# Multimodal token embedding, causal linear attention, then gated low-rank mixture softmax attention

A Trainium2 kernel in raw Bass, and a series of changes to it. Each change is traced through the code, then its result is given.

After an embedding block fills `hid`, the attention block runs eight groups of four samples through a linear layer and then a mixture layer, sixteen group positions in all. `run_iterations` unrolls the edges of each layer and loops the middle in `Fori` bodies of two iterations, and each engine walks the same step list, emitting only the steps it owns. The Tensor engine fills PSUM banks guarded by `fill`, which waits for the event of the bank's last occupant; Scalar and Vector drain them, Pool does small arithmetic, and the sync queue repacks the three-part q and k through DRAM scratch into `pack`. Order between engines comes from `Event` semaphores whose wait values are computed from iteration, shift and index.

## The inputs

The reference program's inputs, by name, type and shape:

~~~text
x: float32 [32, 3, 96, 96]
x_txt: int32 [32, 77]
L0_tok_ln1_g: float32 [768]
L0_tok_ln1_b: float32 [768]
L0_tok_W_proj: float32 [768, 256]
L0_tok_b_proj: float32 [256]
L0_tok_ln2_g: float32 [256]
L0_tok_ln2_b: float32 [256]
L0_tok_cls_token: float32 [1, 1, 256]
L0_tok_pos_emb: float32 [1, 37, 256]
L0_txt_coeff_weight: float32 [50257, 4]
L0_txt_base_embed_weight: float32 [4, 256]
L0_txt_lang_bias: float32 [4, 256]
L0_attn_wq: float32 [256, 256]
L0_attn_wk: float32 [256, 256]
L0_attn_wv: float32 [256, 256]
L0_attn_wo: float32 [256, 256]
L0_ffn_gw1: float32 [64, 256]
L0_ffn_gb1: float32 [64]
L0_ffn_gw2: float32 [8, 64]
L0_ffn_gb2: float32 [8]
L0_ffn_qWm: float32 [256, 256]
L0_ffn_qU: float32 [8, 256, 16]
L0_ffn_qS: float32 [8, 16]
L0_ffn_qV: float32 [8, 16, 256]
L0_ffn_qb: float32 [256]
L0_ffn_kWm: float32 [256, 256]
L0_ffn_kU: float32 [8, 256, 16]
L0_ffn_kS: float32 [8, 16]
L0_ffn_kV: float32 [8, 16, 256]
L0_ffn_kb: float32 [256]
L0_ffn_vWm: float32 [256, 256]
L0_ffn_vU: float32 [8, 256, 16]
L0_ffn_vS: float32 [8, 16]
L0_ffn_vV: float32 [8, 16, 256]
L0_ffn_vb: float32 [256]
L0_ffn_oWm: float32 [256, 256]
L0_ffn_oU: float32 [8, 256, 16]
L0_ffn_oS: float32 [8, 16]
L0_ffn_oV: float32 [8, 16, 256]
L0_ffn_ob: float32 [256]
~~~

## The kernel

This version passes the check below. Parts that the changes do not touch are left out, as marked.

~~~python
from contextlib import ExitStack
import concourse.bass as bass
from concourse import mybir
F32 = mybir.dt.float32
BF16 = mybir.dt.bfloat16
I32 = mybir.dt.int32
U32 = mybir.dt.uint32
ALU = mybir.AluOpType
ACT = mybir.ActivationFunctionType
AX = mybir.AxisListType
B = 32
D = 256
KC = D // 128
HEADS, HD = 16, 16
HALF_HEADS = HEADS // 2
PATCH, CH, SIDE = 16, 3, 96
GRID = SIDE // PATCH
NP = GRID * GRID
PD = CH * PATCH * PATCH
PCH = PD // 128
TXT = 77
IMG = NP + 1
T = TXT + IMG
G = 4
GT = G * T
NG = B // G
NB = 4
GATHER_P = 112
GATHER_N = B * TXT // GATHER_P
E, R, GH = 8, 16, 64
ER = E * R
VW = 32
LN_EPS = 1e-5
DEN_EPS = 1e-6
Q_SCALE = HD ** -0.5
PROJ = ("q", "k", "v", "o")
PARTS = 3
ROWS = 6 * HD
class Event:
    def __init__(self, sem, per_group=1, unit=1, first=0, bias=0):
        self.sem, self.per_group, self.unit, self.first, self.bias = sem, per_group, unit, first, bias
    def of(self, it, shift):
        return self
    def wait(self, eng, it, shift, n, alone=None):
        j, base = it
        done = self.per_group * (base + shift - self.first) + n + 1
        v = self.unit * done + self.bias
        if j is None:
            if done > 0:
                eng.wait_ge(self.sem, v)
            return
        assert v > 0
        eng.wait_ge(self.sem, j * (2 * self.unit * self.per_group) + v)
        if alone is not None:
            eng.sem_inc(alone, 1)
class LayerEvent:
    def __init__(self, linear, mixture, per_group):
        self.events = (Event(linear, per_group), Event(mixture, per_group, first=NG))
    def of(self, it, shift):
        return self.events[is_mixture(it, shift)]
    def wait(self, eng, it, shift, n, alone=None):
        self.of(it, shift).wait(eng, it, shift, n, alone)
class ParityEvent:
    def __init__(self, sems, per_group):
        self.sems, self.per_group = sems, per_group
    def sem(self, it, shift):
        return self.sems[(it[1] + shift) % 2]
    def wait(self, eng, it, shift):
        j, base = it
        v = 16 * self.per_group * ((base + shift) // 2 + 1)
        if j is not None or v > 0:
            eng.wait_ge(self.sem(it, shift), v if j is None else j * (16 * self.per_group) + v)
def is_mixture(it, shift):
    return it[1] + shift >= NG
def sample(it, shift, s):
    j, base = it
    b = G * (base + shift - NG * is_mixture(it, shift)) + s
    return b if j is None else j * (2 * G) + b
def span(it, shift, n=G):
    b = sample(it, shift, 0)
    return slice(b, b + n) if isinstance(b, int) else bass.ds(b, n)
def slot(tensor, r):
    return r if tensor == 0 else PARTS - 1 - r
def run_iterations(eng, body):
    body((None, -2))
    body((None, -1))
    for first in (0, NG):
        with eng.Fori(0, (NG - 2) // 2) as j:
            body((j, first))
            body((j, first + 1))
        body((None, first + NG - 2))
        body((None, first + NG - 1))
def steps_of(it):
    found = []
    for name, *args in LINEAR_STEPS if it[1] < NG - 2 else MIXTURE_STEPS:
        if name == "S":
            shift = 1 if args[0] == G else 0
        elif name.endswith("+"):
            name, shift = name[:-1], 1
            if not is_mixture(it, shift):
                continue
        else:
            shift = GROUP_OF[name]
        group = it[1] + shift
        if it[0] is None and group >= 2 * NG or name in MIXTURE_ONLY and not is_mixture(it, shift):
            continue
        found.append((name, args, shift, it[0] is not None or group >= 0))
    return found
def embed(nc, ctx, A, k):
    with ExitStack() as c:
        def sb(name, shape, dt=F32):
            return c.enter_context(nc.sbuf_tensor(name, shape, dt))
        def sem(name):
            return c.enter_context(nc.semaphore(name))
        HB = B // 2
        PR = HB * GRID
# ... lines 117 to 157 left out
        psX = [c.enter_context(nc.psum_tensor(f"psX{n}", [128, 512], F32)) for n in range(4)]
        psY = [c.enter_context(nc.psum_tensor(f"psY{n}", [128, 512], F32)) for n in range(2)]
        psW = [c.enter_context(nc.psum_tensor(f"psW{n}", [128, 512], F32)) for n in range(2)]
        tok = nc.dram_tensor("tok_scratch", (B, IMG, D), F32).ap()
# ... lines 162 to 194 left out
        NCT = -(-GATHER_N // G)
        with nc.Block() as block:
            @block.sync
            def _(sp):
                for h in range(2):
                    for ch in range(CH):
                        sp.dma_start(ximg[h][:, ch].rearrange("p y x -> p (y x)"),
                                     A["x"][h * HB:(h + 1) * HB, ch].rearrange("b (h y) x -> b h (y x)", h=GRID)
                                     ).then_inc(x_loaded[h], 16)
                for ch in range(CH):
                    sp.dma_start(wraw[:, 2 * ch:2 * ch + 2],
                                 A["tok_W_proj"].rearrange("(h p c) e -> c p h e", c=CH, h=2)[ch]
                                 ).then_inc(tokw_loaded, 16)
                for t, name in ((g1, "tok_ln1_g"), (b1, "tok_ln1_b")):
                    sp.dma_start(t[:].rearrange("p (c h) -> p c h", c=CH),
                                 A[name].rearrange("(h p c) -> p c h", c=CH, h=2),
                                 allow_slow_non_contiguous=True).then_inc(tokw_loaded, 16)
                for t, name in ((bproj, "tok_b_proj"), (g2, "tok_ln2_g"), (b2, "tok_ln2_b")):
                    sp.dma_start(t[:], A[name].partition_broadcast(PR)).then_inc(tokc_loaded, 16)
                patch_pos = A["tok_pos_emb"][0, 1:IMG].rearrange("(h w) e -> h w e", h=GRID)
                sp.dma_start(pos[:], patch_pos.unsqueeze(0).broadcast_to([HB, GRID, GRID, D])
                             ).then_inc(tokc_loaded, 16)
                sp.dma_start(cls[:, 0], A["tok_cls_token"][0, 0].partition_broadcast(B)).then_inc(cls_loaded, 16)
                sp.dma_start(cls[:, 1], A["tok_pos_emb"][0, 0].partition_broadcast(B)).then_inc(cls_loaded, 16)
                sp.wait_ge(cls_ready, 1)
                sp.dma_start(tok[:, 0], cls_out[:]).then_inc(tok_stored, 16)
                for h in range(2):
                    sp.wait_ge(z_ready, h + 1)
                    sp.dma_start(tok[h * HB:(h + 1) * HB, 1:].rearrange("b (h w) e -> b h (w e)", h=GRID),
                                 y[:].rearrange("p w e -> p (w e)")).then_inc(tok_stored, 16)
                    sp.wait_ge(tok_stored, 16 * (h + 2))
                    sp.dma_start(k["hid"][TXT:T, h * HB:(h + 1) * HB],
                                 tok[h * HB:(h + 1) * HB].rearrange("b n e -> n b e")).then_inc(tok_loaded, 16)
                sp.wait_ge(tok_loaded, 32)
            @block.scalar
# ... lines 230 to 299 left out
            def _(pool):
                pool.dma_start(idx[:], A["x_txt"].rearrange("b t -> (b t)").rearrange("(p n) -> p n", p=GATHER_P)
                               ).then_inc(idx_loaded, 16)
                nc.gpsimd.memset(nhalf[:], -0.5).then_inc(const_ready, 1)
                nc.gpsimd.memset(lang[:], 0.0).then_inc(const_ready, 1)
                nc.gpsimd.memset(bscale[:], 0.1).then_inc(const_ready, 1)
                nc.gpsimd.memset(k["ident"][:], 0.0).then_inc(const_ready, 1)
                pool.wait_ge(const_ready, 4)
                nc.gpsimd.affine_select(out=k["ident"][:], in_=k["ident"][:], compare_op=ALU.not_equal, fill=1.0,
                                        base=0, pattern=[[-1, 128]], channel_multiplier=1).then_inc(const_ready, 1)
                nc.gpsimd.affine_select(out=bscale[:], in_=bscale[:], compare_op=ALU.is_ge, fill=float(D) ** 0.5,
                                        base=-NB, pattern=[[0, 1]], channel_multiplier=1).then_inc(const_ready, 1)
                pool.wait_ge(idx_loaded, 16)
                for n in range(GATHER_N):
                    nc.gpsimd.indirect_dma_start(
                        coef[:, n], None, A["txt_coeff_weight"],
                        bass.IndirectOffsetOnAxis(ap=idx[:, n:n + 1], axis=0)).then_inc(gathered, 16)
                nc.gpsimd.memset(k["mask"][:], 1.0).then_inc(const_ready, 1)
                nc.gpsimd.memset(k["lneps_half"][:], -0.5).then_inc(const_ready, 1)
                nc.gpsimd.memset(coefT[:], 1.0).then_inc(const_ready, 1)
                nc.gpsimd.memset(k["h1"][:], 1.0).then_inc(const_ready, 1)
                pool.wait_ge(const_ready, 10)
                nc.gpsimd.affine_select(out=k["mask"][0:TXT, 0:TXT], in_=k["mask"][0:TXT, 0:TXT],
                                        compare_op=ALU.is_ge, fill=0.0, base=0, pattern=[[1, TXT]],
                                        channel_multiplier=-1).then_inc(const_ready, 1)
                nc.gpsimd.affine_select(out=k["mask"][:, TXT:T], in_=k["mask"][:, TXT:T],
                                        compare_op=ALU.is_ge, fill=0.0, base=TXT, pattern=[[1, IMG]],
                                        channel_multiplier=-1).then_inc(const_ready, 1)
                pool.wait_ge(const_ready, 12)
                nc.gpsimd.affine_select(out=k["mask"][:, TXT:T], in_=k["mask"][:, TXT:T],
                                        compare_op=ALU.is_ge, fill=0.0, base=-TXT, pattern=[[0, IMG]],
                                        channel_multiplier=1).then_inc(const_ready, 1)
                nc.gpsimd.iota(k["iota"][:], pattern=[[1, E]], base=0, channel_multiplier=0).then_inc(const_ready, 1)
                pool.wait_ge(const_ready, 14)
                nc.gpsimd.tensor_copy(k["iotaf"][:], k["iota"][:]).then_inc(const_ready, 1)
                for p in range(2):
                    nc.gpsimd.memset(k[f"v_ext{p}"][:], 0.0).then_inc(const_ready, 1)
                pool.wait_ge(const_ready, 17)
                for p in range(2):
                    nc.gpsimd.memset(k[f"v_ext{p}"][:, :, :, HD:HD + 1], 1.0).then_inc(const_ready, 1)
                pool.wait_ge(const_ready, 19)
                for h in range(2):
                    pool.wait_ge(pst, 19 * h + 19)
                    nc.gpsimd.tensor_tensor(prs[:, h], pve[:, h], nhalf[:], ALU.pow).then_inc(prs_ready, 1)
                for h in range(2):
                    pool.wait_ge(yst, 13 * h + 13)
                    nc.gpsimd.tensor_tensor(yrs[:], yve[:], nhalf[:], ALU.pow).then_inc(yrs_ready, 1)
            @block.vector
            def _(dve):
                def patch_stats(h):
# ... lines 350 to 359 left out
                    dve.wait_ge(pst, 19 * h + 18)
                    nc.vector.tensor_scalar(pve[:, h], pmv[:, h, :, 1], LN_EPS, None, ALU.add).then_inc(pst, 1)
                def patch_norm(h, ws=range(GRID)):
                    dve.wait_ge(prs_ready, h + 1)
# ... lines 364 to 389 left out
                for h in range(2):
# ... lines 391 to 403 left out
                    dve.wait_ge(yst, 13 * h + 12)
                    nc.vector.tensor_scalar(yve[:], ymv[:, :, 1], LN_EPS, None, ALU.add).then_inc(yst, 1)
                    dve.wait_ge(yrs_ready, h + 1)
                    for w in range(GRID):
# ... lines 408 to 430 left out
                dve.wait_ge(base_ready, 1)
                nc.vector.tensor_scalar(base5[:], base5[:], bscale[:, 0:1], None, ALU.mult).then_inc(base_ready, 1)
                cT = coefT[0:NB].rearrange("q (p n) -> q n p", n=GATHER_N)
                for m in range(NCT):
# ... lines 435 to 507 left out
                pe.wait_ge(ct_ready, NCT)
                pe.wait_ge(base_ready, 2)
                pe.wait_ge(y_ready, 2 * GRID)
                for n in range(B // 2):
                    if n >= 2:
                        pe.wait_ge(txt_ready, n - 1)
                    for i in range(2):
                        b = 2 * n + i
                        mm = nc.tensor.matmul(psY[n % 2][0:TXT, i * D:(i + 1) * D],
                                              coefT[:, b * TXT:(b + 1) * TXT], base5[:], start=True, stop=True)
                    mm.then_inc(txt_filled, 1)
LINEAR_STEPS = (
    ("LN",), ("AV", 0), ("V", 0), ("TN", 0), ("S", 1), ("LNX",), ("TC", 0), ("XT",), ("OUT", 0),
    ("AV", 1), ("QK", 0), ("TN", 1), ("S", 2), ("TC", 1), ("QK", 1), ("OUT", 1), ("P", 0),
    ("AV", 2), ("QK", 2), ("TN", 2), ("S", 3), ("D", 0), ("TC", 2), ("QK", 3), ("OUT", 2), ("P", 1),
    ("AV", 3), ("S", 4), ("TN", 3), ("PACK", 0), ("V", 1), ("D", 1), ("TC", 3), ("OUT", 3), ("PACK", 1),
)
MIXTURE_STEPS = (
    ("LN",), ("HB",), ("AV", 0), ("V", 0), ("TN", 0), ("D+", 1), ("S", 1), ("LNX",), ("TC", 0), ("OV", 0), ("XT",),
    ("PACK+", 1), ("OUT", 0),
    ("AV", 1), ("G", 0), ("TN", 1), ("S", 2), ("G", 1), ("TC", 1), ("V", 1), ("OV", 1), ("M", 0), ("OUT", 1),
    ("AV", 2), ("G", 2), ("XV", 0), ("TN", 2), ("S", 3), ("M", 1), ("TC", 2), ("XV", 1), ("OV", 2), ("M", 2),
    ("OUT", 2),
    ("M", 3), ("AV", 3), ("QK", 0), ("TN", 3), ("MT",), ("QK", 1), ("TC", 3), ("XV", 2), ("P", 0), ("OV", 3),
    ("QK", 2), ("D", 0), ("OUT", 3), ("PACK", 0), ("QK", 3), ("S", 4), ("P", 1), ("STORE",),
)
GROUP_OF = dict(LN=2, LNX=2, XT=2, QK=2, P=2, D=2, PACK=2, G=2, XV=2, V=1, M=1, MT=1, HB=1,
                AV=0, TN=0, TC=0, OV=0, OUT=0, STORE=0)
MIXTURE_ONLY = ("HB", "G", "XV", "M", "MT", "OV", "STORE")
def attention(nc, A, k, out):
    with ExitStack() as c:
        def sb(name, shape, dt=F32):
            return c.enter_context(nc.sbuf_tensor(f"a_{name}", shape, dt))
        def psum(name, shape):
            return c.enter_context(nc.psum_tensor(f"a_{name}", shape, F32))
        def sem(name):
            return c.enter_context(nc.semaphore(f"a_{name}"))
        def event(name, per_group=1, unit=1, first=0, bias=0):
            return Event(sem(name), per_group, unit, first, bias)
        def layer_event(name, per_group):
            return LayerEvent(sem(f"{name}_lin"), sem(f"{name}_mix"), per_group)
# ... lines 549 to 589 left out
        scratch = [[nc.dram_tensor(f"{n}_scratch{p}", (PARTS, HD, HALF_HEADS, KC, GT), BF16).ap()
# ... lines 591 to 611 left out
        def mixture_event(name, per_group=1, unit=1):
            return event(name, per_group, unit, NG)
# ... lines 614 to 624 left out
        def pair(p):
            return psS[0:T, 2 * p:2 * p + 2, 0:GT].rearrange("p a (h t) -> p a h t", h=G)
        def buffer(it, sh):
            return (it[1] + sh) % 2
        class Ring:
            def __init__(self):
                self.turn = 1
            def take(self):
                self.turn = 1 - self.turn
                return self.turn
        def body_of(part, ring=None):
            def body(it):
                for name, args, sh, live in steps_of(it):
                    if name in part:
                        part[name](it, sh, live, *args)
                    elif ring is not None and name in USES_RING:
                        for _ in range(USES_RING[name]):
                            ring.take()
            return body
        USES_RING = dict(XT=KC, QK=1, V=1, MT=1, G=1, XV=1)
        with nc.Block() as block:
            @block.tensor
            def _(pe):
                occupant = {}
                ring = Ring()
                def fill(it, bank, event_, shift, n):
                    if bank in occupant:
                        ev, sh, m = occupant[bank]
                        ev.wait(pe, it, sh, m)
                    occupant[bank] = (event_, shift, n)
                def next_a(it, event_, shift, n):
                    a = ring.take()
                    fill(it, ("A", a), event_, shift, n)
                    return psA[a]
                def accumulate(ps, *products):
                    for n, (lhsT, rhs) in enumerate(products):
                        mm = nc.tensor.matmul(ps, lhsT, rhs, start=(n == 0), stop=(n == len(products) - 1))
                    return mm
                def XT(it, sh, live):
                    for kc in range(KC):
                        ps = next_a(it, xnT_ready, sh, kc)
# ... lines 666 to 672 left out
                        mm.then_inc(xt_filled.sem, 1)
                def QK(it, sh, live, n):
                    mix = is_mixture(it, sh)
                    ps = next_a(it, qx_ready if mix else qk_relu, sh, n)
# ... lines 677 to 685 left out
                    if mix:
                        if cc == 0:
                            xvs_ready.wait(pe, it, sh, tensor)
                        products.append((k["uT_" + name][:, cols], xvs[tensor][:]))
                    accumulate(ps[:, 0:GT], *products).then_inc(qk_filled.sem, 1)
                def V(it, sh, live, n):
                    mix = is_mixture(it, sh)
# ... lines 693 to 713 left out
                def S(it, sh, live, s):
                    s %= G
                    mix = is_mixture(it, sh)
                    for p in range(2):
                        fill(it, ("S", p), probs_ready, sh, 2 * s + p)
                        if not live:
                            continue
                        if s == 0 and p == 0:
                            if mix:
                                mpacked.wait(pe, it, sh, 2)
                                if it[0] is None:
                                    pe.wait_ge(init_pool, 3)
                            else:
                                packed[0].wait(pe, it, sh)
                                packed[1].wait(pe, it, sh)
                        heads(it, sh, s, ROWS + PARTS if mix else ROWS, pack[1], pack[0], s_filled, p)
                def M(it, sh, live, s):
                    for p in range(2):
# ... lines 732 to 735 left out
                        heads(it, sh, s, ROWS, pack[0], pack[1], m_filled, p)
                def MT(it, sh, live):
                    ps = next_a(it, mneg_ready, sh, 0)
                    max_done.wait(pe, it, sh, 2 * G - 1, alone=passed["pe"])
                    nc.tensor.transpose(ps[0:HEADS * G, 0:T], mrow[:].rearrange("p h b -> p (h b)"),
                                        ident[0:T, 0:T]).then_inc(mt_filled.sem, 1)
                def G_(it, sh, live, n):
                    if n == 0:
                        ps = next_a(it, h1_ready, sh, 0)
# ... lines 745 to 752 left out
                    else:
                        ps = next_a(it, cT_ready, sh, 3)
                        gate.wait(pe, it, sh, 8, alone=passed["pe"])
                        nc.tensor.transpose(ps[:, 0:G], gwide[:].rearrange("p e r -> p (e r)"), ident[0:G, 0:G]
                                            ).then_inc(gt_filled.sem, 1)
                def XV(it, sh, live, n):
                    ps = next_a(it, xvs_ready, sh, n)
                    w, x = k["vT_" + PROJ[n]], xnT[buffer(it, sh)]
                    accumulate(ps[:, 0:GT], *((w[:, kc], x[:, kc]) for kc in range(KC))).then_inc(xv_filled.sem, 1)
                def AV(it, sh, live, s):
                    fill(it, "O", avT_ready, sh, s)
                    if not live:
# ... lines 765 to 774 left out
                    mm.then_inc(av_filled.sem, 1)
                def TN(it, sh, live, s):
                    fill(it, "N", ctx_ready, sh, s)
                    if live:
                        avT_ready.wait(pe, it, sh, s)
                        for n in range(4):
                            mm = nc.tensor.transpose(psN[0:T, n * 128:(n + 1) * 128], avT[:, n], ident[:])
                        mm.then_inc(tn_filled.sem, 1)
                def TC(it, sh, live, s):
                    fill(it, "N", ctxT_ready, sh, 2 * s + 1)
                    if live:
                        for kc in range(KC):
                            mm = nc.tensor.transpose(
                                psN[:, kc * T:(kc + 1) * T],
                                ctxt[:, kc * HALF_HEADS:(kc + 1) * HALF_HEADS].rearrange("p h d -> p (h d)"),
                                ident[0:T, 0:T])
                        mm.then_inc(tc_filled.sem, 1)
                def OV(it, sh, live, s):
                    fill(it, "O", xvo_ready, sh, s)
                    ctxT_ready.wait(pe, it, sh, 2 * s + 1)
                    accumulate(psO[:, 0:T], *((k["vT_o"][:, kc], ctxT[:, kc]) for kc in range(KC))
                               ).then_inc(ov_filled.sem, 1)
                def OUT(it, sh, live, s):
                    mix = is_mixture(it, sh)
                    fill(it, "O", res_ready, sh, s)
                    if not live:
                        return
                    ctxT_ready.wait(pe, it, sh, 2 * s + 1)
                    w = k["mT_o" if mix else "lw_o"]
                    products = [(ctxT[:, kc], w[:, kc]) for kc in range(KC)]
                    if mix:
                        products.append((xvo[:], k["uT_o"][:]))
                    accumulate(psO[0:T, 0:D], *products).then_inc(out_filled.sem, 1)
                run = body_of(dict(XT=XT, QK=QK, V=V, S=S, M=M, MT=MT, G=G_, XV=XV, AV=AV, TN=TN, TC=TC, OV=OV,
                                   OUT=OUT))
                def body(it):
                    for bank, (ev, sh, n) in occupant.items():
                        occupant[bank] = (ev, sh - 1, n)
                    run(it)
                run_iterations(pe, body)
            @block.scalar
            def _(act):
                ring = Ring()
                def XT(it, sh, live):
                    for kc in range(KC):
                        ps = psA[ring.take()]
                        if live:
                            xt_filled.wait(act, it, sh, kc)
                            nc.scalar.activation(xnT[buffer(it, sh)][:, kc], ps[:, 0:GT], ACT.Copy
                                                 ).then_inc(xnT_ready.sem, 1)
                def QK(it, sh, live, n):
                    ps = psA[ring.take()]
                    if not live:
# ... lines 828 to 844 left out
                def P(it, sh, live, tensor):
                    if live:
                        qx_ready.wait(act, it, sh, KC * tensor + KC - 1)
                        stored[tensor].wait(act, it, sh - 1, 0)
                        nc.scalar.activation(parts[tensor][:, slot(tensor, 0)], qx[tensor][:], ACT.Copy
                                             ).then_inc(p1_ready.sem, 1)
                def D_(it, sh, live, tensor):
                    if live and (tensor == 1 or not is_mixture(it, sh)):
                        r_ready[tensor].wait(act, it, sh, 0)
                        nc.scalar.activation(parts[tensor][:, slot(tensor, 1)], qx[tensor][:], ACT.Copy
                                             ).then_inc(p2_ready[tensor].of(it, sh).sem, 1)
                def V(it, sh, live, n):
                    ps = psA[ring.take()]
                    if live:
                        v_filled.wait(act, it, sh, n)
                        nc.scalar.activation(
                            v_ext[buffer(it, sh)][:, 2 * n:2 * n + 2, :, 0:HD],
                            ps[0:T].rearrange("p (b h d) -> p b h d", b=2, h=HEADS), ACT.Copy
                        ).then_inc(v_ready.sem, 1)
                def S(it, sh, live, s):
                    s %= G
                    if not (live and is_mixture(it, sh)):
                        return
                    for p in range(2):
                        s_filled.wait(act, it, sh, 2 * s + p)
                        nc.scalar.activation(
                            probs[s % 2][:, 8 * p:8 * p + 8].rearrange("p (a h) t -> p a h t", a=2),
                            pair(p), ACT.Exp).then_inc(probs_ready.of(it, sh).sem, 1)
                def MT(it, sh, live):
                    ps = psA[ring.take()]
                    mt_filled.wait(act, it, sh, 0)
                    if it[0] is not None or not it[1] + sh == NG:
                        mpart.wait(act, it, sh - 1, 3)
                    nc.scalar.activation(mneg[:], ps[0:HEADS * G, 0:T], ACT.Copy, scale=-1.0
                                         ).then_inc(mneg_ready.sem, 1)
                def G_(it, sh, live, n):
                    ps = psA[ring.take()]
                    if n == 0:
# ... lines 883 to 885 left out
                    if n == 1:
                        gate.wait(act, it, sh, 1)
                        nc.scalar.activation(gexp[:], gdiff[:], ACT.Exp).then_inc(gexp_ready.sem, 1)
                def AV(it, sh, live, s):
                    if live:
                        av_filled.wait(act, it, sh, s)
                        nc.scalar.activation(avT[:].rearrange("p g t -> p (g t)"), psO[:, 0:GT], ACT.Copy
                                             ).then_inc(avT_ready.sem, 1)
                def TC(it, sh, live, s):
                    if live:
                        tc_filled.wait(act, it, sh, s)
                        for kc in range(KC):
                            src = psN[:, kc * T:(kc + 1) * T]
                            if is_mixture(it, sh):
                                nc.scalar.activation(ctxT[:, kc], src, ACT.Identity, bias=k["bias_v"][:, kc:kc + 1]
                                                     ).then_inc(ctxT_ready.sem, 1)
                            else:
                                nc.scalar.activation(ctxT[:, kc], src, ACT.Copy).then_inc(ctxT_ready.sem, 1)
                act.sem_inc(ctxT_ready.sem, 1)
                nc.scalar.mul(k["bias_qs"][:], k["bias_q"][:], Q_SCALE).then_inc(init_act, 1)
                act.wait_ge(init_act, 1)
                run_iterations(act, body_of(dict(XT=XT, QK=QK, P=P, D=D_, V=V, S=S, MT=MT, G=G_, AV=AV, TC=TC), ring))
            @block.vector
            def _(dve):
                ring = Ring()
                def LN(it, sh, live):
                    if not live:
                        return
                    for s in range(G):
                        nc.vector.bn_stats(stat[:, s], hid[:, sample(it, sh, s)]).then_inc(ln_stats.sem, 1)
                    ln_stats.wait(dve, it, sh, G - 1, alone=passed["dve"])
                    for s in range(G):
                        nc.vector.bn_aggr(mv[:, s], stat[:, s]).then_inc(ln_aggr.sem, 1)
                    ln_aggr.wait(dve, it, sh, G - 1)
                    nc.vector.tensor_scalar(ve[:], mv[:, :, 1], LN_EPS, None, ALU.add).then_inc(ln_var.sem, 1)
                def LNX(it, sh, live):
                    if not live:
                        return
                    xt_filled.wait(dve, it, sh - 1, KC - 1)
                    ln_rstd.wait(dve, it, sh, 0)
                    for s in range(G):
                        nc.vector.tensor_scalar(xn[:, s], hid[:, sample(it, sh, s)], mv[:, s, 0:1], rstd[:, s:s + 1],
                                                ALU.subtract, ALU.mult).then_inc(xn_ready.sem, 1)
                def QK(it, sh, live, n):
                    ring.take()
                    if live and not is_mixture(it, sh):
# ... lines 932 to 936 left out
                def P(it, sh, live, tensor):
                    if tensor == 1 and is_mixture(it, sh):
                        p1_ready.wait(dve, it, sh, tensor)
                        nc.vector.tensor_tensor(qx[1][:], qx[1][:], parts[1][:, slot(1, 0)], ALU.subtract
                                                ).then_inc(r_ready[1].of(it, sh).sem, 1)
                def D_(it, sh, live, tensor):
                    if not is_mixture(it, sh):
                        return
                    if tensor == 0:
                        r_ready[0].wait(dve, it, sh, 0)
                        nc.vector.tensor_copy(parts[0][:, slot(0, 1)], qx[0][:]
                                              ).then_inc(p2_ready[0].of(it, sh).sem, 1)
                    else:
                        p2_ready[1].wait(dve, it, sh, 0)
                        nc.vector.tensor_tensor(parts[1][:, slot(1, 2)], qx[1][:], parts[1][:, slot(1, 1)],
                                                ALU.subtract).then_inc(p3_ready[1].of(it, sh).sem, 1)
                def S(it, sh, live, s):
                    s %= G
                    if not live or is_mixture(it, sh):
                        return
                    for p in range(2):
                        s_filled.wait(dve, it, sh, 2 * s + p)
                        nc.vector.tensor_tensor(
                            probs[s % 2][:, 8 * p:8 * p + 8].rearrange("p (a h) t -> p a h t", a=2), pair(p),
                            k["mask"][:].unsqueeze(1).unsqueeze(1).broadcast_to([T, 2, G, T]), ALU.mult
                        ).then_inc(probs_ready.of(it, sh).sem, 1)
                def M(it, sh, live, s):
                    for p in range(2):
                        m_filled.wait(dve, it, sh, 2 * s + p)
                        nc.vector.tensor_reduce(mrow[:, 8 * p:8 * p + 8, s].rearrange("p (a h) -> p a h", a=2),
                                                pair(p), AX.X, ALU.max).then_inc(max_done.sem, 1)
                def MT(it, sh, live):
                    ring.take()
                    mneg_ready.wait(dve, it, sh, 0)
# ... lines 971 to 978 left out
                    nc.vector.tensor_tensor(mparts[:, 2], mneg[:], mparts[:, 1], ALU.subtract).then_inc(mpart.sem, 1)
                def G_(it, sh, live, n):
                    ps = psA[ring.take()]
                    if n == 0:
# ... lines 983 to 990 left out
                    else:
                        gt_filled.wait(dve, it, sh, 0)
                        for i in range(4):
                            nc.vector.tensor_scalar(cT[:, i, span(it, sh)], ps[:, 0:G], k["svals"][:, i:i + 1], None,
                                                    ALU.mult).then_inc(cT_ready.sem, 1)
                def XV(it, sh, live, n):
                    ps = psA[ring.take()]
                    dst = xvs[n] if n < 2 else xvs_v[buffer(it, sh)]
# ... lines 999 to 1004 left out
                    ).then_inc(xvs_ready.sem, 1)
                def TN(it, sh, live, s):
                    if not live:
                        return
                    tn_filled.wait(dve, it, sh, s)
                    ps = psN[0:T].rearrange("p (h w) -> p h w", w=VW)
                    nc.vector.tensor_scalar(den[:], ps[:, :, HD], 0.0 if is_mixture(it, sh) else DEN_EPS, None,
                                            ALU.add).then_inc(den_ready.sem, 1)
                    den_ready.wait(dve, it, sh, s)
                    nc.vector.reciprocal(rden[:], den[:]).then_inc(rden_ready.sem, 1)
                    rden_ready.wait(dve, it, sh, s)
                    nc.vector.tensor_tensor(ctxt[:], ps[:, :, 0:HD], rden[:].unsqueeze(2).broadcast_to([T, HEADS, HD]),
                                            ALU.mult).then_inc(ctx_ready.sem, 1)
                def OV(it, sh, live, s):
                    b = sample(it, sh, s)
                    ov_filled.wait(dve, it, sh, s)
                    nc.vector.tensor_scalar(xvo[:], psO[:, 0:T],
                                            cT[:, 3, slice(b, b + 1) if it[0] is None else bass.ds(b, 1)],
                                            None, ALU.mult).then_inc(xvo_ready.sem, 1)
                def OUT(it, sh, live, s):
                    if live:
                        hb = hid[:, sample(it, sh, s)]
                        out_filled.wait(dve, it, sh, s)
                        if is_mixture(it, sh) and s == 0:
                            hob_ready.wait(dve, it, sh, 0)
                        nc.vector.tensor_tensor(hb, psO[0:T, 0:D], hb, ALU.add).then_inc(res_ready.sem, 1)
                dve.sem_inc(res_ready.sem, 1)
                run_iterations(dve, body_of(dict(LN=LN, LNX=LNX, QK=QK, P=P, D=D_, S=S, M=M, MT=MT, G=G_, XV=XV,
                                                 TN=TN, OV=OV, OUT=OUT), ring))
            @block.gpsimd
            def _(pool):
                def LN(it, sh, live):
                    if live:
                        ln_var.wait(pool, it, sh, 0)
                        nc.gpsimd.tensor_tensor(rstd[:], ve[:], k["lneps_half"][:], ALU.pow).then_inc(ln_rstd.sem, 1)
                def P(it, sh, live, tensor):
                    if live and (tensor == 0 or not is_mixture(it, sh)):
                        p1_ready.wait(pool, it, sh, tensor)
                        nc.gpsimd.tensor_tensor(qx[tensor][:], qx[tensor][:], parts[tensor][:, slot(tensor, 0)],
                                                ALU.subtract).then_inc(r_ready[tensor].of(it, sh).sem, 1)
                def D_(it, sh, live, tensor):
                    if live and (tensor == 0 or not is_mixture(it, sh)):
                        p2_ready[tensor].wait(pool, it, sh, 0)
                        nc.gpsimd.tensor_tensor(parts[tensor][:, slot(tensor, 2)], qx[tensor][:],
                                                parts[tensor][:, slot(tensor, 1)], ALU.subtract
                                                ).then_inc(p3_ready[tensor].of(it, sh).sem, 1)
                def G_(it, sh, live, n):
                    if n != 1:
                        return
                    def chained(e, ins):
                        ins.then_inc(gate.sem, 1)
                        gate.wait(pool, it, sh, e, alone=passed["pool"])
                    top_ready.wait(pool, it, sh, 1, alone=passed["pool"])
                    chained(0, nc.gpsimd.tensor_copy(topf[:], topi[:, 0:2]))
                    chained(1, nc.gpsimd.tensor_tensor(gdiff[:], top[:, 1:2], top[:, 0:1], ALU.subtract))
                    gexp_ready.wait(pool, it, sh, 0, alone=passed["pool"])
                    chained(2, nc.gpsimd.tensor_scalar(gden[:], gexp[:], 1.0, None, ALU.add))
                    chained(3, nc.gpsimd.tensor_tensor(gval[:, 0:1], gden[:], minus1[:], ALU.pow))
                    chained(4, nc.gpsimd.tensor_tensor(gval[:, 1:2], gexp[:], gval[:, 0:1], ALU.mult))
                    for i in range(2):
                        chained(5 + i, nc.gpsimd.tensor_scalar(
                            gsel[:, i], k["iotaf"][:], topf[:, i:i + 1], gval[:, i:i + 1], ALU.is_equal, ALU.mult))
                    chained(7, nc.gpsimd.tensor_tensor(gates[:], gsel[:, 0], gsel[:, 1], ALU.add))
                    chained(8, nc.gpsimd.tensor_copy(gwide[:], gates[:].unsqueeze(2).broadcast_to([G, E, R])))
                def HB(it, sh, live):
                    hg = hid[:, span(it, sh)]
                    xn_ready.wait(pool, it, sh, G - 1)
                    nc.gpsimd.tensor_tensor(hg, hg, k["ob"][:].unsqueeze(1).broadcast_to([T, G, D]), ALU.add
                                            ).then_inc(hob_ready.sem, 1)
                for p in range(2):
                    nc.gpsimd.memset(pack[1][p][ROWS:ROWS + PARTS], 1.0).then_inc(init_pool, 1)
                    pool.wait_ge(init_pool, p + 1)
                nc.gpsimd.memset(minus1[:], -1.0).then_inc(init_pool, 1)
                pool.wait_ge(init_pool, 3)
                run_iterations(pool, body_of(dict(LN=LN, P=P, D=D_, G=G_, HB=HB)))
            @block.sync
            def _(sp):
                def PACK(it, sh, live, n):
                    if not live:
                        return
                    par, done = buffer(it, sh), packed[n].sem(it, sh)
                    p3_ready[n].wait(sp, it, sh, 0, alone=passed["sp"])
                    sp.dma_start(scratch[n][par].rearrange("r d h c t -> (d h) r (c t)"),
                                 parts[n][:].rearrange("p r c t -> p r (c t)")).then_inc(stored[n].sem, 16)
                    s_filled.wait(sp, it, sh - 2, 2 * G - 1, alone=passed["sp"])
                    stored[n].wait(sp, it, sh, 0, alone=passed["sp"])
                    src = scratch[n][par].rearrange("r d h c t -> (r d) (h c t)")
                    dst = pack[n][par][:].rearrange("p h t -> p (h t)")
                    first = 0 if n == 0 else HD
                    sp.dma_start(dst[0:3 * HD], src).then_inc(done, 16)
                    sp.dma_start(dst[3 * HD:5 * HD], src[first:first + 2 * HD]).then_inc(done, 16)
                    sp.dma_start(dst[5 * HD:6 * HD], src[2 * first:2 * first + HD]).then_inc(done, 16)
                def MT(it, sh, live):
                    mpart.wait(sp, it, sh, 3, alone=passed["sp"])
                    for r in range(PARTS):
                        sp.dma_start(pack[0][buffer(it, sh)][ROWS + r:ROWS + r + 1].rearrange("p h t -> p (h t)"),
                                     mparts[:, r]).then_inc(mpacked.sem, 16)
                def STORE(it, sh, live):
                    res_ready.wait(sp, it, sh, G - 1, alone=passed["sp"])
                    bs = span(it, sh)
                    sp.dma_start(out[bs, IMG:T].rearrange("b t d -> t b d"), hid[0:TXT, bs]).then_inc(stores.sem, 16)
                    sp.dma_start(out[bs, 0:IMG].rearrange("b t d -> t b d"), hid[TXT:T, bs]).then_inc(stores.sem, 16)
                run_iterations(sp, body_of(dict(PACK=PACK, MT=MT, STORE=STORE)))
                sp.wait_ge(stores.sem, 16 * 2 * NG)
def program(nc, A, out):
    with ExitStack() as c:
        k = {}
        def keep(name, shape, dt=F32):
            k[name] = c.enter_context(nc.sbuf_tensor(name, shape, dt))
# ... lines 1114 to 1138 left out
def kernel(**inputs):
# ... lines 1140 to 1144 left out
    for name, value in inputs.items():
        a = np.ascontiguousarray(value)
        arrays[f"in_{name}"] = a
        aps[name.removeprefix("L0_")] = nc.dram_tensor(f"in_{name}", a.shape, mybir.dt.from_np(a.dtype),
                                                       kind="ExternalInput").ap()
    out = nc.dram_tensor("out", (B, T, D), F32, kind="ExternalOutput").ap()
# ... lines 1151 to 1153 left out
~~~

## The check

Each version is built for the chip and then run in the instruction-level simulator with its race detector on. The run must end, and the outputs must be finite and agree with the reference within bounds. A version can fail by a data race (a PSUM bank conflict among them), a semaphore race, a deadlock, NaN or inf, wrong values, a read of memory that it has not written, or a refusal by the build. The simulator fills memory that was never written with NaN and refuses most reads of bytes that still belong to an earlier tile.

## Change 1, to the kernel above

~~~diff
--- before.py
+++ after.py
@@ -803,6 +803,7 @@
                     w = k["mT_o" if mix else "lw_o"]
                     products = [(ctxT[:, kc], w[:, kc]) for kc in range(KC)]
                     if mix:
+                        xvo_ready.wait(pe, it, sh, s)
                         products.append((xvo[:], k["uT_o"][:]))
                     accumulate(psO[0:T, 0:D], *products).then_inc(out_filled.sem, 1)
                 run = body_of(dict(XT=XT, QK=QK, V=V, S=S, M=M, MT=MT, G=G_, XV=XV, AV=AV, TN=TN, TC=TC, OV=OV,
~~~

The change makes the Tensor engine's mixture branch of `OUT` wait on `xvo_ready` for sample `s` before issuing the matmul that reads `xvo`. Two things are to be checked: whether Vector's `OV` for that sample can always reach its increment without needing this `OUT` first, and whether the wait's value matches the `xvo_ready` count, both in the `Fori` bodies and in the unrolled iterations.

On Vector, `OV` waits for `ov_filled` of sample `s`, writes `xvo` and increments `xvo_ready` once. The Tensor engine's `OV` `s` stands ahead of `OUT` `s` in `MIXTURE_STEPS`, and Vector walks the same list. The latest `OUT` ahead of Vector's `OV` `s` is that of the sample before (for `s` = 0, sample 3 of the iteration before), which needs `out_filled` of that earlier sample. Nothing on the way to the increment needs `OUT` `s`.

`xvo_ready` gains four counts per group, 32 over groups 8 to 15. Bank "O" is filled in the order `AV` `s`, `OV` `s`, `OUT` `s`. `OV` records `xvo_ready` with shift 0 and index `s`, because `GROUP_OF` gives both `OV` and `OUT` shift 0. So `fill(it, "O", res_ready, sh, s)` in `OUT` already calls `ev.wait(pe, it, sh, m)` on the same event with the same iteration, shift and index.

The new line computes the identical number, with the `j` term in a `Fori` body and without it when unrolled. The Tensor engine has just passed that value. In iterations 6 and 7 `mix` is False, so neither wait is emitted.

Verdict: it passes the check.

Result: the version passed the check.

## Change 2, to the kernel above

~~~diff
--- before.py
+++ after.py
@@ -1071,12 +1071,15 @@
                     xn_ready.wait(pool, it, sh, G - 1)
                     nc.gpsimd.tensor_tensor(hg, hg, k["ob"][:].unsqueeze(1).broadcast_to([T, G, D]), ALU.add
                                             ).then_inc(hob_ready.sem, 1)
-                for p in range(2):
-                    nc.gpsimd.memset(pack[1][p][ROWS:ROWS + PARTS], 1.0).then_inc(init_pool, 1)
-                    pool.wait_ge(init_pool, p + 1)
                 nc.gpsimd.memset(minus1[:], -1.0).then_inc(init_pool, 1)
-                pool.wait_ge(init_pool, 3)
-                run_iterations(pool, body_of(dict(LN=LN, P=P, D=D_, G=G_, HB=HB)))
+                body = body_of(dict(LN=LN, P=P, D=D_, G=G_, HB=HB))
+                def run(it):
+                    body(it)
+                    if it[0] is None and it[1] == NG - 2:
+                        for p in range(2):
+                            nc.gpsimd.memset(pack[1][p][ROWS:ROWS + PARTS], 1.0).then_inc(init_pool, 1)
+                            pool.wait_ge(init_pool, p + 2)
+                run_iterations(pool, run)
             @block.sync
             def _(sp):
                 def PACK(it, sh, live, n):
~~~

The change moves Pool's two memsets of the extra rows of `pack[1]` from the prologue to after iteration `(None, NG - 2)`, and drops the prologue waits on `init_pool`. Two things are to be checked: whether the memset of `minus1` is ordered before the `pow` in `G_` reads it, and whether both `pack[1]` memsets finish before the first mixture `S` matmul without a cyclic wait.

The `pow` is `chained(3, ...)`. Ahead of it `gate.wait` has waited for `chained(0)` to `chained(2)`, all issued after the memset of `minus1`. By the Trainium skill's "GPSIMD Engine Reference", an instruction completes when all eight cores are done, and its "TensorE: Matmul & The Clock Gate" makes each Q7 core strict FIFO. The memset is therefore finished; this place holds.

`init_pool` reaches 3, and the first mixture `S` matmul, `("S", 4)` of iteration 7, waits for 3. Pool's iteration 6 needs nothing from iteration 7, so no circle closes.

Pool's last step in iteration 6 is `D` 0, since `P` 1 of group 8 is Vector's. Its subtract writes `parts[0][:, slot(0, 2)]` on 128 partitions and increments `p3_ready[0]`, which Pool never waits for. The memset of `pack[1][0][ROWS:ROWS + PARTS]`, partitions 96 to 98, follows directly. The GPSIMD page lets a core start the next instruction once its own share is done. Core 0, which serves an instruction's first 16 partitions and reaches 96-111, can write there while core 6 still writes `parts[0]`. The two writes touch different bytes, but two cores writing the same 16 partitions with no order between them is a hazard of its own: a data race.

Verdict: it fails with a data race.

Result: the version failed with a data race.

~~~text
RaceCondition: Serialization hazard (Pool instruction with Q7 core 6 writing SBUF partitions 96-111 then Pool instruction with Q7 core 0 writing SBUF partitions 96-111): the earlier instruction is Pool instruction #104 and engine Pool is only synchronized with Pool instructions through #103 when the current instruction issues; two Q7 cores both reading, or both writing, the same 16 SBUF partitions at the same time can corrupt data and hang the Pool engine (seen on trn2 hardware). Make the Pool engine wait for the earlier instruction's completion before it issues the current one.
Earlier instruction:
[cut]
~~~

## Change 3, on top of change 1

~~~diff
--- before.py
+++ after.py
@@ -93,7 +93,7 @@
 def steps_of(it):
     found = []
     for name, *args in LINEAR_STEPS if it[1] < NG - 2 else MIXTURE_STEPS:
-        if name == "S":
+        if name in ("S", "SX"):
             shift = 1 if args[0] == G else 0
         elif name.endswith("+"):
             name, shift = name[:-1], 1
@@ -517,19 +517,24 @@
                                               coefT[:, b * TXT:(b + 1) * TXT], base5[:], start=True, stop=True)
                     mm.then_inc(txt_filled, 1)
 LINEAR_STEPS = (
-    ("LN",), ("AV", 0), ("V", 0), ("TN", 0), ("S", 1), ("LNX",), ("TC", 0), ("XT",), ("OUT", 0),
-    ("AV", 1), ("QK", 0), ("TN", 1), ("S", 2), ("TC", 1), ("QK", 1), ("OUT", 1), ("P", 0),
-    ("AV", 2), ("QK", 2), ("TN", 2), ("S", 3), ("D", 0), ("TC", 2), ("QK", 3), ("OUT", 2), ("P", 1),
-    ("AV", 3), ("S", 4), ("TN", 3), ("PACK", 0), ("V", 1), ("D", 1), ("TC", 3), ("OUT", 3), ("PACK", 1),
+    ("LN",),
+    ("AV", 0), ("S", 1), ("SX", 1, 0), ("TN", 0), ("V", 0), ("LNX",), ("TC", 0), ("SX", 1, 1), ("V", 1),
+    ("AV", 1), ("S", 2), ("SX", 2, 0), ("TN", 1), ("OUT", 0), ("XT",), ("TC", 1), ("SX", 2, 1), ("QK", 0),
+    ("AV", 2), ("S", 3), ("SX", 3, 0), ("TN", 2), ("OUT", 1), ("QK", 1), ("TC", 2), ("SX", 3, 1), ("P", 0), ("QK", 2),
+    ("AV", 3), ("S", 4), ("SX", 4, 0), ("TN", 3), ("OUT", 2), ("D", 0), ("SX", 4, 1), ("PACK", 0), ("TC", 3),
+    ("QK", 3), ("P", 1), ("OUT", 3), ("D", 1), ("PACK", 1),
 )
 MIXTURE_STEPS = (
-    ("LN",), ("HB",), ("AV", 0), ("V", 0), ("TN", 0), ("D+", 1), ("S", 1), ("LNX",), ("TC", 0), ("OV", 0), ("XT",),
-    ("PACK+", 1), ("OUT", 0),
-    ("AV", 1), ("G", 0), ("TN", 1), ("S", 2), ("G", 1), ("TC", 1), ("V", 1), ("OV", 1), ("M", 0), ("OUT", 1),
-    ("AV", 2), ("G", 2), ("XV", 0), ("TN", 2), ("S", 3), ("M", 1), ("TC", 2), ("XV", 1), ("OV", 2), ("M", 2),
-    ("OUT", 2),
-    ("M", 3), ("AV", 3), ("QK", 0), ("TN", 3), ("MT",), ("QK", 1), ("TC", 3), ("XV", 2), ("P", 0), ("OV", 3),
-    ("QK", 2), ("D", 0), ("OUT", 3), ("PACK", 0), ("QK", 3), ("S", 4), ("P", 1), ("STORE",),
+    ("LN",), ("HB",),
+    ("AV", 0), ("S", 1), ("SX", 1, 0), ("SX", 1, 1), ("D+", 1), ("TN", 0), ("V", 0), ("LNX",), ("TC", 0),
+    ("PACK+", 1), ("XT",), ("OV", 0),
+    ("AV", 1), ("S", 2), ("SX", 2, 0), ("SX", 2, 1), ("TN", 1), ("OUT", 0), ("V", 1), ("G", 0), ("TC", 1), ("G", 1),
+    ("M", 0), ("OV", 1),
+    ("AV", 2), ("S", 3), ("SX", 3, 0), ("SX", 3, 1), ("TN", 2), ("OUT", 1), ("G", 2), ("XV", 0), ("TC", 2),
+    ("M", 1), ("XV", 1), ("OV", 2), ("M", 2), ("QK", 0),
+    ("AV", 3), ("M", 3), ("TN", 3), ("OUT", 2), ("QK", 1), ("TC", 3), ("MT",), ("P", 0), ("XV", 2), ("OV", 3),
+    ("QK", 2), ("D", 0), ("OUT", 3), ("PACK", 0), ("S", 4), ("SX", 4, 0), ("SX", 4, 1), ("QK", 3), ("P", 1),
+    ("STORE",),
 )
 GROUP_OF = dict(LN=2, LNX=2, XT=2, QK=2, P=2, D=2, PACK=2, G=2, XV=2, V=1, M=1, MT=1, HB=1,
                 AV=0, TN=0, TC=0, OV=0, OUT=0, STORE=0)
@@ -862,11 +867,9 @@
                             v_ext[buffer(it, sh)][:, 2 * n:2 * n + 2, :, 0:HD],
                             ps[0:T].rearrange("p (b h d) -> p b h d", b=2, h=HEADS), ACT.Copy
                         ).then_inc(v_ready.sem, 1)
-                def S(it, sh, live, s):
+                def SX(it, sh, live, s, p):
                     s %= G
-                    if not (live and is_mixture(it, sh)):
-                        return
-                    for p in range(2):
+                    if live and is_mixture(it, sh):
                         s_filled.wait(act, it, sh, 2 * s + p)
                         nc.scalar.activation(
                             probs[s % 2][:, 8 * p:8 * p + 8].rearrange("p (a h) t -> p a h t", a=2),
@@ -905,7 +908,7 @@
                 act.sem_inc(ctxT_ready.sem, 1)
                 nc.scalar.mul(k["bias_qs"][:], k["bias_q"][:], Q_SCALE).then_inc(init_act, 1)
                 act.wait_ge(init_act, 1)
-                run_iterations(act, body_of(dict(XT=XT, QK=QK, P=P, D=D_, V=V, S=S, MT=MT, G=G_, AV=AV, TC=TC), ring))
+                run_iterations(act, body_of(dict(XT=XT, QK=QK, P=P, D=D_, V=V, SX=SX, MT=MT, G=G_, AV=AV, TC=TC), ring))
             @block.vector
             def _(dve):
                 ring = Ring()
@@ -951,11 +954,9 @@
                         p2_ready[1].wait(dve, it, sh, 0)
                         nc.vector.tensor_tensor(parts[1][:, slot(1, 2)], qx[1][:], parts[1][:, slot(1, 1)],
                                                 ALU.subtract).then_inc(p3_ready[1].of(it, sh).sem, 1)
-                def S(it, sh, live, s):
+                def SX(it, sh, live, s, p):
                     s %= G
-                    if not live or is_mixture(it, sh):
-                        return
-                    for p in range(2):
+                    if live and not is_mixture(it, sh):
                         s_filled.wait(dve, it, sh, 2 * s + p)
                         nc.vector.tensor_tensor(
                             probs[s % 2][:, 8 * p:8 * p + 8].rearrange("p (a h) t -> p a h t", a=2), pair(p),
@@ -1019,7 +1020,7 @@
                 def OV(it, sh, live, s):
                     b = sample(it, sh, s)
                     ov_filled.wait(dve, it, sh, s)
-                    nc.vector.tensor_scalar(xvo[:], psO[:, 0:T],
+                    nc.vector.tensor_scalar(xvo[:], psN[:, 0:T],
                                             cT[:, 3, slice(b, b + 1) if it[0] is None else bass.ds(b, 1)],
                                             None, ALU.mult).then_inc(xvo_ready.sem, 1)
                 def OUT(it, sh, live, s):
@@ -1030,7 +1031,7 @@
                             hob_ready.wait(dve, it, sh, 0)
                         nc.vector.tensor_tensor(hb, psO[0:T, 0:D], hb, ALU.add).then_inc(res_ready.sem, 1)
                 dve.sem_inc(res_ready.sem, 1)
-                run_iterations(dve, body_of(dict(LN=LN, LNX=LNX, QK=QK, P=P, D=D_, S=S, M=M, MT=MT, G=G_, XV=XV,
+                run_iterations(dve, body_of(dict(LN=LN, LNX=LNX, QK=QK, P=P, D=D_, SX=SX, M=M, MT=MT, G=G_, XV=XV,
                                                  TN=TN, OV=OV, OUT=OUT), ring))
             @block.gpsimd
             def _(pool):
~~~

The change reorders both step lists, splits the readers of `S` into `SX` steps per pair, and makes Vector's `OV` read `psN`. Two things are to be checked: whether the bank Vector reads after `ov_filled` is the one the Tensor engine's `OV` fills and guards, and whether every `fill` wait on `probs_ready` can be met in the new order of all queues.

The Tensor engine's `OV` keeps `fill(it, "O", xvo_ready, sh, s)` and `accumulate(psO[:, 0:T], ...)`, so the `vT_o` product lands in `psO`. Vector waits for `ov_filled` and reads `psN[:, 0:T]`. The last writer there is `TC` `s`, whose `kc` 0 transpose fills columns 0 to 113.

The accesses are ordered. `OV` waited for `ctxT_ready` index `2 * s + 1`, so Scalar has left `psN`. `TN` `s + 1` stands behind `AV` `s + 1`, whose `fill` of "O" waits for `xvo_ready`; after sample 3, `OUT` 3's `fill` does. No race arises, but `xvo` is computed from the transposed context of heads 0 to 7. `OUT` multiplies it by `uT_o` and adds it to `hid` for every sample of groups 8 to 15.

`S` fills `("S", p)` under `probs_ready` index `2 * s + p`. Both `SX` halves precede the next `S` in the list: `SX` 1 1 before `S` 2, `SX` 4 1 before the next iteration's `S` 1. `SX` waits only for `s_filled` of its own earlier `S`, so these waits are met. The kernel ends with finite, wrong outputs.

Verdict: it gives wrong values.

Result: the version gave wrong values.

~~~text
output 0 (32, 114, 256): relative error 1.779e-01 (under 2e-2 is asked for); farthest at (19, 23, 2): -0.8490715026855469 for 13.433574676513672
~~~

## Change 4, on top of change 1

~~~diff
--- before.py
+++ after.py
@@ -93,7 +93,7 @@
 def steps_of(it):
     found = []
     for name, *args in LINEAR_STEPS if it[1] < NG - 2 else MIXTURE_STEPS:
-        if name == "S":
+        if name in ("S", "SX"):
             shift = 1 if args[0] == G else 0
         elif name.endswith("+"):
             name, shift = name[:-1], 1
@@ -517,19 +517,23 @@
                                               coefT[:, b * TXT:(b + 1) * TXT], base5[:], start=True, stop=True)
                     mm.then_inc(txt_filled, 1)
 LINEAR_STEPS = (
-    ("LN",), ("AV", 0), ("V", 0), ("TN", 0), ("S", 1), ("LNX",), ("TC", 0), ("XT",), ("OUT", 0),
-    ("AV", 1), ("QK", 0), ("TN", 1), ("S", 2), ("TC", 1), ("QK", 1), ("OUT", 1), ("P", 0),
-    ("AV", 2), ("QK", 2), ("TN", 2), ("S", 3), ("D", 0), ("TC", 2), ("QK", 3), ("OUT", 2), ("P", 1),
-    ("AV", 3), ("S", 4), ("TN", 3), ("PACK", 0), ("V", 1), ("D", 1), ("TC", 3), ("OUT", 3), ("PACK", 1),
+    ("LN",),
+    ("AV", 0), ("S", 1), ("SX", 1, 0), ("TN", 0), ("V", 0), ("LNX",), ("TC", 0), ("SX", 1, 1), ("V", 1),
+    ("AV", 1), ("S", 2), ("SX", 2, 0), ("TN", 1), ("OUT", 0), ("XT",), ("TC", 1), ("SX", 2, 1), ("QK", 0),
+    ("AV", 2), ("S", 3), ("SX", 3, 0), ("TN", 2), ("OUT", 1), ("QK", 1), ("TC", 2), ("SX", 3, 1), ("P", 0), ("QK", 2),
+    ("AV", 3), ("S", 4), ("SX", 4, 0), ("TN", 3), ("OUT", 2), ("D", 0), ("SX", 4, 1), ("PACK", 0), ("TC", 3),
+    ("QK", 3), ("P", 1), ("OUT", 3), ("D", 1), ("PACK", 1),
 )
 MIXTURE_STEPS = (
-    ("LN",), ("HB",), ("AV", 0), ("V", 0), ("TN", 0), ("D+", 1), ("S", 1), ("LNX",), ("TC", 0), ("OV", 0), ("XT",),
-    ("PACK+", 1), ("OUT", 0),
-    ("AV", 1), ("G", 0), ("TN", 1), ("S", 2), ("G", 1), ("TC", 1), ("V", 1), ("OV", 1), ("M", 0), ("OUT", 1),
-    ("AV", 2), ("G", 2), ("XV", 0), ("TN", 2), ("S", 3), ("M", 1), ("TC", 2), ("XV", 1), ("OV", 2), ("M", 2),
-    ("OUT", 2),
-    ("M", 3), ("AV", 3), ("QK", 0), ("TN", 3), ("MT",), ("QK", 1), ("TC", 3), ("XV", 2), ("P", 0), ("OV", 3),
-    ("QK", 2), ("D", 0), ("OUT", 3), ("PACK", 0), ("QK", 3), ("S", 4), ("P", 1), ("STORE",),
+    ("LN",), ("HB",), ("D+", 1), ("PACK+", 1),
+    ("AV", 0), ("S", 1), ("SX", 1, 0), ("TN", 0), ("V", 0), ("LNX",), ("TC", 0), ("SX", 1, 1), ("XT",), ("OV", 0),
+    ("AV", 1), ("S", 2), ("SX", 2, 0), ("TN", 1), ("G", 0), ("OUT", 0), ("V", 1), ("TC", 1), ("G", 1), ("SX", 2, 1),
+    ("M", 0), ("OV", 1),
+    ("AV", 2), ("S", 3), ("SX", 3, 0), ("TN", 2), ("OUT", 1), ("G", 2), ("XV", 0), ("TC", 2), ("SX", 3, 1),
+    ("M", 1), ("XV", 1), ("OV", 2), ("M", 2), ("QK", 0),
+    ("AV", 3), ("M", 3), ("TN", 3), ("OUT", 2), ("QK", 1), ("TC", 3), ("MT",), ("P", 0), ("XV", 2), ("OV", 3),
+    ("QK", 2), ("D", 0), ("OUT", 3), ("PACK", 0), ("QK", 3), ("S", 4), ("SX", 4, 0), ("SX", 4, 1), ("P", 1),
+    ("STORE",),
 )
 GROUP_OF = dict(LN=2, LNX=2, XT=2, QK=2, P=2, D=2, PACK=2, G=2, XV=2, V=1, M=1, MT=1, HB=1,
                 AV=0, TN=0, TC=0, OV=0, OUT=0, STORE=0)
@@ -790,9 +794,9 @@
                                 ident[0:T, 0:T])
                         mm.then_inc(tc_filled.sem, 1)
                 def OV(it, sh, live, s):
-                    fill(it, "O", xvo_ready, sh, s)
+                    fill(it, "N", xvo_ready, sh, s)
                     ctxT_ready.wait(pe, it, sh, 2 * s + 1)
-                    accumulate(psO[:, 0:T], *((k["vT_o"][:, kc], ctxT[:, kc]) for kc in range(KC))
+                    accumulate(psN[:, 0:T], *((k["vT_o"][:, kc], ctxT[:, kc]) for kc in range(KC))
                                ).then_inc(ov_filled.sem, 1)
                 def OUT(it, sh, live, s):
                     mix = is_mixture(it, sh)
@@ -862,11 +866,9 @@
                             v_ext[buffer(it, sh)][:, 2 * n:2 * n + 2, :, 0:HD],
                             ps[0:T].rearrange("p (b h d) -> p b h d", b=2, h=HEADS), ACT.Copy
                         ).then_inc(v_ready.sem, 1)
-                def S(it, sh, live, s):
+                def SX(it, sh, live, s, p):
                     s %= G
-                    if not (live and is_mixture(it, sh)):
-                        return
-                    for p in range(2):
+                    if live and is_mixture(it, sh):
                         s_filled.wait(act, it, sh, 2 * s + p)
                         nc.scalar.activation(
                             probs[s % 2][:, 8 * p:8 * p + 8].rearrange("p (a h) t -> p a h t", a=2),
@@ -905,7 +907,7 @@
                 act.sem_inc(ctxT_ready.sem, 1)
                 nc.scalar.mul(k["bias_qs"][:], k["bias_q"][:], Q_SCALE).then_inc(init_act, 1)
                 act.wait_ge(init_act, 1)
-                run_iterations(act, body_of(dict(XT=XT, QK=QK, P=P, D=D_, V=V, S=S, MT=MT, G=G_, AV=AV, TC=TC), ring))
+                run_iterations(act, body_of(dict(XT=XT, QK=QK, P=P, D=D_, V=V, SX=SX, MT=MT, G=G_, AV=AV, TC=TC), ring))
             @block.vector
             def _(dve):
                 ring = Ring()
@@ -951,11 +953,9 @@
                         p2_ready[1].wait(dve, it, sh, 0)
                         nc.vector.tensor_tensor(parts[1][:, slot(1, 2)], qx[1][:], parts[1][:, slot(1, 1)],
                                                 ALU.subtract).then_inc(p3_ready[1].of(it, sh).sem, 1)
-                def S(it, sh, live, s):
+                def SX(it, sh, live, s, p):
                     s %= G
-                    if not live or is_mixture(it, sh):
-                        return
-                    for p in range(2):
+                    if live and not is_mixture(it, sh):
                         s_filled.wait(dve, it, sh, 2 * s + p)
                         nc.vector.tensor_tensor(
                             probs[s % 2][:, 8 * p:8 * p + 8].rearrange("p (a h) t -> p a h t", a=2), pair(p),
@@ -1019,7 +1019,7 @@
                 def OV(it, sh, live, s):
                     b = sample(it, sh, s)
                     ov_filled.wait(dve, it, sh, s)
-                    nc.vector.tensor_scalar(xvo[:], psO[:, 0:T],
+                    nc.vector.tensor_scalar(xvo[:], psN[:, 0:T],
                                             cT[:, 3, slice(b, b + 1) if it[0] is None else bass.ds(b, 1)],
                                             None, ALU.mult).then_inc(xvo_ready.sem, 1)
                 def OUT(it, sh, live, s):
@@ -1030,7 +1030,7 @@
                             hob_ready.wait(dve, it, sh, 0)
                         nc.vector.tensor_tensor(hb, psO[0:T, 0:D], hb, ALU.add).then_inc(res_ready.sem, 1)
                 dve.sem_inc(res_ready.sem, 1)
-                run_iterations(dve, body_of(dict(LN=LN, LNX=LNX, QK=QK, P=P, D=D_, S=S, M=M, MT=MT, G=G_, XV=XV,
+                run_iterations(dve, body_of(dict(LN=LN, LNX=LNX, QK=QK, P=P, D=D_, SX=SX, M=M, MT=MT, G=G_, XV=XV,
                                                  TN=TN, OV=OV, OUT=OUT), ring))
             @block.gpsimd
             def _(pool):
~~~

The change reorders both step lists, splits the readers of `S` into per-pair `SX` steps, and moves `OV` from `psO` to `psN` on both engines. Two things are to be checked: whether Vector has finished reading `psN` before the next `TN` overwrites it, including across `Fori` passes, and whether `D+` and `PACK+` at the head of `MIXTURE_STEPS` leave no cyclic wait.

In a mixture group, `TN`, `TC` and `OV` fill bank "N" in that order for each sample. `OV` records `xvo_ready` with index `s`, and Vector increments it with the `tensor_scalar` that reads `psN[:, 0:T]`. The `fill` in `TN` `s + 1` waits for that count; at the next iteration the record becomes shift -1, index 3.

The `Fori` body of base 8 is traced once, after iteration 7, which emits no `OV`, so the `fill` in its `TN` 0 waits only for `ctxT_ready` index 7. From the second pass on, the base 9 body ran just before it. There `OUT` 3 held the Tensor engine at `xvo_ready.wait(pe, it, sh, s)` with `s` = 3, ahead of that `TN` 0 in its queue. Vector's read is finished.

`D+` is emitted in iterations 7 to 14. Scalar's copy waits for `r_ready[1]` from Vector's `P` 1 of the preceding iteration, Vector's subtract for that copy, and `PACK+` for `p3_ready[1]`, `s_filled` at shift -1 index 7, and its own `stored`. Ahead stand `LN`, which waits on its own chain, and `HB`, which waits for the preceding `LNX`. Each wait names an earlier step, so no circle forms.

Verdict: it passes the check.

Result: the version passed the check.

## Change 5, on top of change 4

~~~diff
--- before.py
+++ after.py
@@ -525,14 +525,15 @@
     ("QK", 3), ("P", 1), ("OUT", 3), ("D", 1), ("PACK", 1),
 )
 MIXTURE_STEPS = (
-    ("LN",), ("HB",), ("D+", 1), ("PACK+", 1),
-    ("AV", 0), ("S", 1), ("SX", 1, 0), ("TN", 0), ("V", 0), ("LNX",), ("TC", 0), ("SX", 1, 1), ("XT",), ("OV", 0),
-    ("AV", 1), ("S", 2), ("SX", 2, 0), ("TN", 1), ("G", 0), ("OUT", 0), ("V", 1), ("TC", 1), ("G", 1), ("SX", 2, 1),
+    ("LN",), ("HB",),
+    ("AV", 0), ("S", 1), ("SX", 1, 0), ("SX", 1, 1), ("D+", 1), ("TN", 0), ("V", 0), ("LNX",), ("TC", 0),
+    ("PACK+", 1), ("XT",), ("OV", 0),
+    ("AV", 1), ("S", 2), ("SX", 2, 0), ("SX", 2, 1), ("TN", 1), ("OUT", 0), ("V", 1), ("G", 0), ("TC", 1), ("G", 1),
     ("M", 0), ("OV", 1),
-    ("AV", 2), ("S", 3), ("SX", 3, 0), ("TN", 2), ("OUT", 1), ("G", 2), ("XV", 0), ("TC", 2), ("SX", 3, 1),
+    ("AV", 2), ("S", 3), ("SX", 3, 0), ("SX", 3, 1), ("TN", 2), ("OUT", 1), ("G", 2), ("XV", 0), ("TC", 2),
     ("M", 1), ("XV", 1), ("OV", 2), ("M", 2), ("QK", 0),
     ("AV", 3), ("M", 3), ("TN", 3), ("OUT", 2), ("QK", 1), ("TC", 3), ("MT",), ("P", 0), ("XV", 2), ("OV", 3),
-    ("QK", 2), ("D", 0), ("OUT", 3), ("PACK", 0), ("QK", 3), ("S", 4), ("SX", 4, 0), ("SX", 4, 1), ("P", 1),
+    ("QK", 2), ("D", 0), ("OUT", 3), ("PACK", 0), ("S", 4), ("SX", 4, 0), ("SX", 4, 1), ("QK", 3), ("P", 1),
     ("STORE",),
 )
 GROUP_OF = dict(LN=2, LNX=2, XT=2, QK=2, P=2, D=2, PACK=2, G=2, XV=2, V=1, M=1, MT=1, HB=1,
~~~

The change reorders `MIXTURE_STEPS`: `D+` and `PACK+` move later, both `SX` halves follow their `S`, `G` 0 follows `OUT` 0 and `V` 1, and `S` 4 precedes `QK` 3. Two things are to be checked: whether `pack[1]` is stored and loaded before `M` 0 reads it, and whether `S` 4 ahead of `QK` 3 leaves every engine's waits satisfiable.

`PACK+` 1 stores `parts[1]`, waits for `stored`, and issues three loads into `pack[1]`, 48 counts on the semaphore of that parity. Vector's `D+` feeds it through `p3_ready[1]`, and Scalar's `D+` copy feeds Vector through `p2_ready[1]`. That copy needs `r_ready[1]` from the preceding iteration's `P` 1. Now `D+` follows `SX` 1 1, which needs only `s_filled` of `S` 1. `PACK+` also needs `s_filled` at shift -1, index 7, from the preceding iteration.

All these steps stand ahead of `M` 0. The diff moves list entries and leaves every semaphore wait and increment in the step functions as it was, so `M` 0 is held for the loads as before, and the loads need nothing from it.

`S` 4 for a mixture group waits for `mpacked`. Its three DMAs come from the `MT` steps on Tensor, Scalar, Vector and the sync queue, all ahead of `S` 4; in iteration 6, group 7 instead needs loads issued in iteration 5. `SX` 4 waits for `s_filled` of that `S`. `QK` 3 takes the `psA` slot that `XV` 2 used, and Vector's `XV` 2 is also ahead of `S` 4. Nothing that `S` 4 needs lies behind `QK` 3, so every queue proceeds.

Verdict: it passes the check.

Result: the version passed the check.
